# Five gather slots instead of six, start-up of the x split moved from GpSimd to VectorE, and the waits around the split rearranged

A Trainium2 kernel in raw Bass, reviewed for correctness before it was run.

## The reference

~~~python
import numpy as np
import jax
import jax.numpy as jnp
def _softmax(x, axis=-1):
    return jax.nn.softmax(x, axis=axis)
def _gelu(x):
    return jax.nn.gelu(x, approximate=True)
def _silu(x):
    return jax.nn.silu(x)
def _sigmoid(x):
    return jax.nn.sigmoid(x)
def _layernorm(x, axis=-1, eps=1e-5):
    m = jnp.mean(x, axis=axis, keepdims=True)
    v = jnp.var(x, axis=axis, keepdims=True)
    return (x - m) / jnp.sqrt(v + eps)
def _scatter_add(tgt, idx, src, axis=0):
    return tgt.at[idx].add(src)
def _segment_sum(src, seg, n):
    return jax.ops.segment_sum(src, seg, n)
kernel_name = 'mk_adj_resnorm_d1_adj_256_f7d502'
def setup_inputs(seed: int = 0):
    np.random.seed(seed)
    _w = jnp.asarray
    def _rec_inputs():
        import jax
        import jax.numpy as jnp
        _gk = jax.random.key(seed)
        x = -0.0005146 + 1 * jax.random.normal(jax.random.fold_in(_gk, 1), (8, 2048, 256), jnp.float32)
        _a = jax.random.bernoulli(jax.random.fold_in(_gk, 2), 0.00195312, (8, 2048, 2048))
        adj = _a.astype(jnp.int32)
        return x, adj
    x, adj = _rec_inputs()
    def _L0_gnn_setup():
        import jax, jax.numpy as jnp
        import numpy as np
        B, N, C, OUT, S = (4, 2048, 256, 256, 25)
        DENSITY = 0.008
        key = jax.random.key(seed)
        kA, kX, kW = jax.random.split(key, 3)
        A = jax.random.bernoulli(kA, DENSITY, (B, N, N)).astype(jnp.int32)
        X = jax.random.normal(kX, (B, N, C), dtype=jnp.float32)
        W = jax.random.normal(kW, (2 * C, OUT), dtype=jnp.float32) * np.float32(1.0 / np.sqrt(2 * C))
        b = jnp.zeros((OUT,), dtype=jnp.float32)
        return {'A': A, 'X': X, 'W': W, 'b': b}
    _L0_gnn_all = _L0_gnn_setup()
    _L0_gnn_in = {k: v for k, v in _L0_gnn_all.items() if k in ('W', 'b', )}
    del _L0_gnn_all
    return {
        "x": x,
        "adj": adj,
        "L0_gnn_W": _L0_gnn_in["W"],
        "L0_gnn_b": _L0_gnn_in["b"],
    }
def reference(x, adj, L0_gnn_W, L0_gnn_b):
    import jax
    import jax.numpy as jnp
    def _L0_gnn_ref(A, X, W, b):
        import jax, jax.numpy as jnp
        import numpy as np
        B, N, C, OUT, S = (4, 2048, 256, 256, 25)
        DENSITY = 0.008
        mask = A != 0
        neg_inf = jnp.float32(-jnp.inf)
        pri = -jnp.arange(N, dtype=jnp.float32)
        scores = jnp.where(mask, pri, neg_inf)
        vals, idx = jax.lax.top_k(scores, S)
        valid = vals > neg_inf
        feats = jax.vmap(lambda x, i: x[i])(X, idx)
        feats = jnp.where(valid[..., None], feats, neg_inf)
        agg = feats.max(axis=2)
        degree = mask.sum(axis=-1)
        agg = jnp.where((degree <= S)[..., None], jnp.maximum(agg, 0.0), agg)
        h = jnp.concatenate([X, agg], axis=-1)
        out = jax.nn.relu(jnp.einsum('bnf,fo->bno', h, W) + b)
        return out
    x = _layernorm(x + _L0_gnn_ref(adj, x, L0_gnn_W, L0_gnn_b), axis=-1)
    return x
_drawn_inputs = setup_inputs
def setup_inputs(seed=0):
    import zlib
    import numpy as np
    out = dict(_drawn_inputs(seed))
    spreads = {'L0_gnn_b': (0.0, 0.1)}
    factors = {}
    for name, (base, spread) in spreads.items():
        noise = np.random.default_rng([zlib.crc32(name.encode()), seed]).standard_normal(out[name].shape)
        drawn = base * np.exp(spread * noise) if base else spread * noise
        out[name] = jnp.asarray(drawn.astype(out[name].dtype))
    for name, factor in factors.items():
        out[name] = (out[name] * factor).astype(out[name].dtype)
    return out
~~~

## The kernel before

This version passed the check below.

~~~python
from contextlib import ExitStack
import concourse.bass as bass
from concourse import mybir
P = 128
ALU = mybir.AluOpType
ACT = mybir.ActivationFunctionType
AX_X = mybir.AxisListType.X
BF16 = mybir.dt.bfloat16
F16 = mybir.dt.float16
F32 = mybir.dt.float32
I32 = mybir.dt.int32
U32 = mybir.dt.uint32
S = 25
SLOTS = 6
WORD = 16
QUARTERS = 4
PARTS = 3
UNROLL = 4
RANKS = 32
RING = 5
EPS = 1e-5
LOWEST = -3.4028234663852886e38
TRANSPOSE, PREFIX, FETCH, EXTRAS, MERGE, PROJECT, LINEAR, NORM, SCALE, STORE = 1, 2, 3, 4, 6, 7, 8, 8, 9, 10
AHEAD = 13
LEAD = 3
WARM = 12
def graph_layer(nc, x, adj, w, b, out):
    B, N, C = x.shape
    TILES = B * N // P
    CHUNKS = N // P
    CPQ = CHUNKS // QUARTERS
    PAIRS = CHUNKS // 2
    GROUPS = N // WORD
    GPC = P // WORD
    K = 2 * C // P
    x_rows = x.rearrange("b n c -> (b n) c")
    x_tiles = x.rearrange("b (t p) c -> (b t) p c", p=P)
    adj_tiles = adj.rearrange("b (t p) m -> (b t) p m", p=P)
    out_tiles = out.rearrange("b (t p) c -> (b t) p c", p=P)
    with ExitStack() as ctx:
        def sb(name, shape, dt=F32):
            return ctx.enter_context(nc.sbuf_tensor(name, shape, dt))
        def ps(name, shape, dt=F32):
            return ctx.enter_context(nc.psum_tensor(name, shape, dt))
        def sem(name):
            return ctx.enter_context(nc.semaphore(name))
        adj_t = sb("adj_t", [P, 4, N], I32)
        sign_t = sb("sign_t", [P, 2, N], BF16)
        mask_T = sb("mask_T", [P, 4, CHUNKS, P], BF16)
        first_T = sb("first_T", [P, 4, CHUNKS, P], BF16)
        g_key = sb("g_key", [P, N], F16)
        top_words = sb("top_words", [P, 2, 8], I32)
        group_id = sb("group_id", [P, 2, 8], I32)
        bits = sb("bits", [P, 2, 8, WORD], I32)
        column = sb("column", [P, 2, 8, WORD])
        found = sb("found", [P, 2, 8, WORD])
        extras = sb("extras", [P, 4, 8])
        valid = sb("valid", [P, 4, 8])
        offset = sb("offset", [P, 2, 8])
        index = sb("index", [P, 4, 8], U32)
        gathered = sb("gathered", [P, 2, SLOTS, C])
        pair_max = sb("pair_max", [P, 2, 2, C])
        half_max = sb("half_max", [P, 2, C])
        chunk_max = sb("chunk_max", [P, 4, C])
        merged = sb("merged", [P, 2, C])
        agg = sb("agg", [P, 2, C])
        x_t = sb("x_t", [P, 4, C])
        h_T = sb("h_T", [P, 2, K, P])
        y_t = sb("y_t", [P, 4, C])
        stats = sb("stats", [P, 2, 6])
        mean_var = sb("mean_var", [P, 4, 2])
        std = sb("std", [P, 4])
        rstd = sb("rstd", [P, 4])
        shift = sb("shift", [P, 4])
        out_t = sb("out_t", [P, 2, C])
        x_parts = sb("x_parts", [P, 2 * CHUNKS, PARTS, C], BF16)
        x_ahead = sb("x_ahead", [P, 4, C])
        x_rest = sb("x_rest", [P, 2, C])
        iota_i = sb("iota_i", [P, P], I32)
        ident_f = sb("ident_f", [P, P])
        ident_b = sb("ident_b", [P, P], BF16)
        first_w = sb("first_w", [P, P], BF16)
        word_i = sb("word_i", [P, GPC], I32)
        word_a = sb("word_a", [P, GPC])
        word_b = sb("word_b", [P, GPC])
        word_w = sb("word_w", [P, GPC], BF16)
        word_less = sb("word_less", [P, GPC], BF16)
        bit_of = sb("bit_of", [P, WORD], I32)
        place = sb("place", [P, WORD])
        group_row = sb("group_row", [1, GROUPS], BF16)
        ones_b = sb("ones_b", [1, P], BF16)
        ones_b3 = sb("ones_b3", [PARTS, P], BF16)
        b_split = sb("b_split", [1, PARTS, C], BF16)
        b_rest = sb("b_rest", [1, C])
        b_parts = sb("b_parts", [PARTS, C], BF16)
        ones_col = sb("ones_col", [P, 1])
        w_t = sb("w_t", [P, K, C])
        b_row = sb("b_row", [1, C])
        eps_t = sb("eps_t", [P, 1])
        own_i = sb("own_i", [P, UNROLL], I32)
        local_i = sb("local_i", [P, UNROLL], I32)
        own_f = sb("own_f", [P, UNROLL])
        local_f = sb("local_f", [P, UNROLL])
        crowded = sb("crowded", [P, 1])
        crowded_i = sb("crowded_i", [1, 1], I32)
        descending = sb("descending", [P, N], F16)
        ranks = sb("ranks", [P, RANKS], F16)
        g_valid = sb("g_valid", [P, S])
        g_offset = sb("g_offset", [P, 2, S])
        g_index = sb("g_index", [P, S], U32)
        floor = sb("floor", [P, 1])
        from_end = sb("from_end", [P, 1])
        mask_ps = ps("mask_ps", [P, 8, P], BF16)
        prefix_ps = ps("prefix_ps", [P, CPQ, P])
        fetch_ps = ps("fetch_ps", [P, 4, 2, C])
        words_ps = ps("words_ps", [P, 512])
        h_ps = ps("h_ps", [P, K, P])
        consts_landed = sem("consts_landed")
        bias_spread = sem("bias_spread")
        pool_consts = sem("pool_consts")
        dve_consts = sem("dve_consts")
        sp_gate = sem("sp_gate")
        pool_gate = sem("pool_gate")
        dve_gate = sem("dve_gate")
        act_gate = sem("act_gate")
        pe_gate = sem("pe_gate")
        adj_landed = [sem(f"adj_landed_{r}") for r in range(4)]
        ahead_landed = [sem(f"ahead_landed_{r}") for r in range(4)]
        x_landed = [sem(f"x_landed_{r}") for r in range(4)]
        rows_landed = [sem(f"rows_landed_{r}") for r in range(2)]
        out_stored = [sem(f"out_stored_{r}") for r in range(2)]
        signed = sem("signed")
        mask_full = sem("mask_full")
        mask_ready = sem("mask_ready")
        prefix_full = sem("prefix_full")
        first_ready = sem("first_ready")
        fetch_full = sem("fetch_full")
        fetch_read = sem("fetch_read")
        words_full = sem("words_full")
        words_read = sem("words_read")
        index_ready = sem("index_ready")
        agg_ready = sem("agg_ready")
        h_full = sem("h_full")
        h_ready = sem("h_ready")
        linear_full = sem("linear_full")
        y_ready = sem("y_ready")
        var_ready = sem("var_ready")
        std_ready = sem("std_ready")
        scale_ready = sem("scale_ready")
        out_ready = sem("out_ready")
        split_done = sem("split_done")
        high_ready = sem("high_ready")
        rest_ready = sem("rest_ready")
        mid_ready = sem("mid_ready")
        dve_chain = sem("dve_chain")
        flag_summed = sem("flag_summed")
        flag_ready = sem("flag_ready")
        g_desc = sem("g_desc")
        g_adj_landed = sem("g_adj_landed")
        g_x_landed = sem("g_x_landed")
        g_adj_used = sem("g_adj_used")
        g_index_ready = sem("g_index_ready")
        g_row_landed = [sem(f"g_row_landed_{r}") for r in range(RING)]
        g_rows_free = sem("g_rows_free")
        g_agg_ready = sem("g_agg_ready")
        g_transposed = sem("g_transposed")
        g_h_ready = sem("g_h_ready")
        g_linear_ready = sem("g_linear_ready")
        g_relu_ready = sem("g_relu_ready")
        g_var_ready = sem("g_var_ready")
        g_std_ready = sem("g_std_ready")
        g_scale_ready = sem("g_scale_ready")
        g_out_ready = sem("g_out_ready")
        g_out_stored = sem("g_out_stored")
        block = ctx.enter_context(nc.Block())
        def wait(eng, s, value, gate=None):
            if isinstance(value, int):
                if value > 0:
                    eng.wait_ge(s, value)
            else:
                eng.wait_ge(s, value)
                if gate is not None:
                    eng.sem_inc(gate, 1)
        def run_steps(eng, step):
            for s in range(WARM):
                step(s, s % UNROLL)
            with eng.Fori(WARM // UNROLL, TILES // UNROLL) as g:
                for u in range(UNROLL):
                    step(g * UNROLL + u, u)
            for s in range(TILES, TILES + STORE + 1):
                step(s, s % UNROLL)
        def alive(t):
            return not isinstance(t, int) or 0 <= t < TILES
        def turn(t, u, lag, ring):
            r = (u - lag) % ring
            return r, ((t - r) // ring + 1) if isinstance(t, int) else None
        def landed(eng, sems, t, u, lag, per=16, gate=None):
            ring = len(sems)
            r = (u - lag) % ring
            if isinstance(t, int):
                eng.wait_ge(sems[r], per * (t // ring + 1))
            else:
                wait(eng, sems[r], (t - r) * (per // ring) + per, gate)
        def dram(ap, t):
            if isinstance(t, int):
                return ap[t]
            return ap[bass.ds(t, 1), :, :].rearrange("a p m -> (a p) m")
        def part_of(a, k):
            if isinstance(a, int):
                return x_parts[:, a % (2 * CHUNKS), k, :]
            return x_parts[:, bass.ds(a & (2 * CHUNKS - 1), 1), k, :].rearrange("p a f -> p (a f)")
        def load_ahead(sp, a, r):
            t = a % TILES if isinstance(a, int) else a & (TILES - 1)
            wait(sp, rest_ready, a - 3, sp_gate)
            sp.dma_start(x_ahead[:, r, :], dram(x_tiles, t)).then_inc(ahead_landed[r], 16)
        @block.sync
        def _(sp):
            def load_adj(t, r):
                wait(sp, signed, QUARTERS * (t - 3), sp_gate)
                sp.dma_start(adj_t[:, r, :], dram(adj_tiles, t)).then_inc(adj_landed[r], 16)
            for a in range(4):
                load_ahead(sp, a, a)
            load_adj(0, 0)
            sp.dma_start(w_t[:], w.rearrange("(k p) n -> p k n", p=P)).then_inc(consts_landed, 16)
            sp.dma_start(b_row[:], b.rearrange("(a n) -> a n", a=1)).then_inc(consts_landed, 16)
            for t in range(1, LEAD):
                load_adj(t, t)
            sp.wait_ge(dve_consts, 1)
            sp.dma_start(b_parts[:], b_split[:]).then_inc(bias_spread, 16)
            for a in range(4, AHEAD + 1):
                load_ahead(sp, a, a % 4)
            def step(s, u):
                t = s + LEAD
                if alive(t):
                    load_adj(t, (u + LEAD) % 4)
                a = s + AHEAD + 1
                if not isinstance(s, int) or s < TILES:
                    load_ahead(sp, a, (u + AHEAD + 1) % 4)
                t = s - (PROJECT - 2)
                if alive(t):
                    wait(sp, y_ready, t - 3, sp_gate)
                    r = (u - (PROJECT - 2)) % 4
                    sp.dma_start(x_t[:, r, :], dram(x_tiles, t)).then_inc(x_landed[r], 16)
                t = s - STORE
                if alive(t):
                    wait(sp, out_ready, t + 1, sp_gate)
                    r = (u - STORE) % 2
                    sp.dma_start(dram(out_tiles, t), out_t[:, r, :]).then_inc(out_stored[r], 16)
            for s in range(WARM):
                step(s, s % UNROLL)
            with sp.Fori(WARM // UNROLL, TILES // UNROLL - 1) as g:
                for u in range(UNROLL):
                    step(g * UNROLL + u, u)
            for s in range(TILES - UNROLL, TILES + STORE + 1):
                step(s, s % UNROLL)
            for r in range(2):
                sp.wait_ge(out_stored[r], 16 * TILES // 2)
            sp.wait_ge(flag_ready, 1)
            flag = sp.value_load(crowded_i[0:1, 0:1], min_val=0, max_val=1)
            with sp.If(flag > 0):
                with sp.Fori(0, TILES) as t:
                    wait(sp, g_adj_used, t + 1, sp_gate)
                    sp.dma_start(adj_t[:, 0, :], dram(adj_tiles, t)).then_inc(g_adj_landed, 16)
                    wait(sp, g_scale_ready, t + 1, sp_gate)
                    sp.dma_start(x_t[:, 0, :], dram(x_tiles, t)).then_inc(g_x_landed, 16)
                    wait(sp, g_out_ready, t + 1, sp_gate)
                    sp.dma_start(dram(out_tiles, t), out_t[:, 0, :]).then_inc(g_out_stored, 16)
                    wait(sp, g_out_stored, 16 * (t + 1), sp_gate)
        @block.gpsimd
        def _(pool):
            chain = [0]
            def done(ins):
                chain[0] += 1
                ins.then_inc(pool_gate, 1)
                pool.wait_ge(pool_gate, chain[0])
            G = nc.gpsimd
            G.memset(ident_f[:], 0.0).then_inc(pool_gate, 1)
            G.memset(word_a[:], 0.0).then_inc(pool_gate, 1)
            G.memset(ones_b3[:], 1.0)
            G.memset(ones_b[:], 1.0)
            G.memset(ones_col[:], 1.0)
            G.memset(crowded[:], 0.0)
            G.memset(eps_t[:], EPS)
            chain[0] = 2
            pool.wait_ge(pool_gate, 2)
            done(G.affine_select(out=ident_f[:], in_=ident_f[:], compare_op=ALU.not_equal, fill=1.0, base=0,
                                 pattern=[[-1, P]], channel_multiplier=1))
            done(G.iota(iota_i[:], [[1, P]], base=0, channel_multiplier=-1))
            done(G.iota(word_i[:], [[-WORD, GPC]], base=0, channel_multiplier=1))
            done(G.iota(bits[:, 0, 0, :], [[1, WORD]], base=0, channel_multiplier=0))
            done(G.iota(bits[:, 1, :, :], [[1, GROUPS]], base=0, channel_multiplier=0))
            done(G.iota(own_i[:], [[P, UNROLL]], base=-2 * UNROLL * P, channel_multiplier=1))
            G.drain().then_inc(pool_consts, 1)
            def rest_of(a, r):
                wait(pool, split_done, a - 1, pool_gate)
                wait(pool, high_ready, a + 1, pool_gate)
                G.tensor_tensor(x_rest[:, r % 2, :], x_ahead[:, r, :], part_of(a, 0), ALU.subtract).then_inc(rest_ready, 1)
            def low_of(a, r):
                wait(pool, mid_ready, a + 1, pool_gate)
                G.tensor_tensor(part_of(a, 2), x_rest[:, r % 2, :], part_of(a, 1), ALU.subtract).then_inc(split_done, 1)
            rest_of(0, 0)
            for a in range(AHEAD):
                if a + 1 < AHEAD:
                    rest_of(a + 1, (a + 1) % 4)
                low_of(a, a % 4)
            def step(s, u):
                if not isinstance(s, int) or s < TILES:
                    rest_of(s + AHEAD, (u + AHEAD) % 4)
                t = s - EXTRAS
                if alive(t):
                    wait(pool, index_ready, t + 1, pool_gate)
                    wait(pool, agg_ready, t - 1, pool_gate)
                    r = (u - EXTRAS) % 2
                    for j in range(SLOTS):
                        if j == SLOTS // 2 and (not isinstance(s, int) or s < TILES):
                            low_of(s + AHEAD, (u + AHEAD) % 4)
                        G.indirect_dma_start(
                            out=gathered[:, r, j, :], out_offset=None, in_=x_rows[:, :],
                            in_offset=bass.IndirectOffsetOnAxis(ap=index[:, (u - EXTRAS) % 4, j:j + 1], axis=0),
                        ).then_inc(rows_landed[r], 16)
                elif not isinstance(s, int) or s < TILES:
                    low_of(s + AHEAD, (u + AHEAD) % 4)
            run_steps(pool, step)
            pool.wait_ge(flag_ready, 1)
            flag = pool.value_load(crowded_i[0:1, 0:1], min_val=0, max_val=1)
            with pool.If(flag > 0):
                G.iota(adj_t[:, 1, :], [[-1, N]], base=N, channel_multiplier=0).then_inc(g_desc, 1)
                G.iota(own_i[:, 0:1], [[0, 1]], base=-P, channel_multiplier=1).then_inc(g_desc, 1)
                with pool.Fori(0, TILES) as t:
                    wait(pool, g_index_ready, t + 1, pool_gate)
                    for j in range(S):
                        wait(pool, g_rows_free, t * S + (j + 1), pool_gate)
                        G.indirect_dma_start(
                            out=gathered[:, 0, j % RING, :], out_offset=None, in_=x_rows[:, :],
                            in_offset=bass.IndirectOffsetOnAxis(ap=g_index[:, j:j + 1], axis=0),
                        ).then_inc(g_row_landed[j % RING], 16)
        @block.vector
        def _(dve):
            V = nc.vector
            linear = h_ps.ap().rearrange("p k n -> p (k n)")[:, 0:C]
            count = [0]
            def done(ins):
                count[0] += 1
                ins.then_inc(dve_chain, 1)
                return count[0]
            def need(n):
                dve.wait_ge(dve_chain, n)
            dve.wait_ge(pool_consts, 1)
            done(V.tensor_copy(ident_b[:], ident_f[:]))
            need(done(V.tensor_scalar(found[:, 0].rearrange("p a b -> p (a b)"), iota_i[:], 0.0, -2.0, ALU.is_gt, ALU.mult)))
            done(V.tensor_tensor(first_w[:], found[:, 0].rearrange("p a b -> p (a b)"), ident_f[:], ALU.add))
            need(done(V.tensor_scalar(bits[:, 0, 1, :], bits[:, 0, 0, :], 0, None, ALU.bitwise_and)))
            need(done(V.tensor_scalar(bits[:, 0, 1, :], bits[:, 0, 1, :], GROUPS, None, ALU.bitwise_or)))
            need(done(V.tensor_tensor(bit_of[:], bits[:, 0, 1, :], bits[:, 0, 0, :], ALU.logical_shift_left)))
            done(V.tensor_scalar(place[:], bits[:, 0, 0, :], 1.0, None, ALU.add))
            need(done(V.tensor_copy(group_row[0:1, :], bits[0:1, 1].rearrange("p a b -> p (a b)"))))
            need(done(V.tensor_copy(word_b[:], word_i[:])))
            for j in range(WORD):
                need(done(V.tensor_scalar(column[:, 0, 0, 0:GPC], word_b[:], float(j), float(GROUPS << j), ALU.is_equal, ALU.mult)))
                need(done(V.tensor_tensor(word_a[:], word_a[:], column[:, 0, 0, 0:GPC], ALU.add)))
            need(done(V.tensor_copy(word_w[:], word_a[:])))
            need(done(V.tensor_scalar(word_less[:], word_a[:], -1.0, None, ALU.mult)))
            dve.wait_ge(consts_landed, 32)
            need(done(V.tensor_copy(b_split[:, 0, :], b_row[:])))
            need(done(V.tensor_tensor(b_rest[:], b_row[:], b_split[:, 0, :], ALU.subtract)))
            need(done(V.tensor_copy(b_split[:, 1, :], b_rest[:])))
            need(done(V.tensor_tensor(b_split[:, 2, :], b_rest[:], b_split[:, 1, :], ALU.subtract)))
            dve.sem_inc(dve_consts, 1)
            def restart():
                need(count[0])
                dve.sem_clear(dve_chain)
                count[0] = 0
            restart()
            def step(s, u):
                if u == 0:
                    need(done(V.tensor_scalar(own_i[:], own_i[:], UNROLL * P, None, ALU.add)))
                    done(V.tensor_copy(own_f[:], own_i[:]))
                    need(done(V.tensor_scalar(local_i[:], own_i[:], N - 1, None, ALU.bitwise_and)))
                    need(done(V.tensor_scalar(local_f[:], local_i[:], 1.0, None, ALU.add)))
                fetch, words, merge, norm, scale = s - FETCH, s - EXTRAS, s - MERGE, s - NORM, s - SCALE
                f4, e4, e2, m4, m2 = (u - FETCH) % 4, (u - EXTRAS) % 4, (u - EXTRAS) % 2, (u - MERGE) % 4, (u - MERGE) % 2
                n4, n2, s4 = (u - NORM) % 4, (u - NORM) % 2, (u - SCALE) % 4
                f2 = (u - FETCH) % 2
                step_of = {}
                def chunk_pair(i):
                    if alive(fetch):
                        wait(dve, fetch_full, PAIRS * fetch + (i + 1))
                        to, new = pair_max[:, i % 2], fetch_ps[:, i % 4]
                        if i == 0:
                            ins = V.tensor_scalar(to, new, 0.0, None, ALU.max)
                        else:
                            wait(dve, fetch_read, PAIRS * fetch + i)
                            ins = V.tensor_tensor(to, new, pair_max[:, (i - 1) % 2], ALU.max)
                        ins.then_inc(fetch_read, 1)
                def merge_slot(j):
                    if alive(merge) and j < SLOTS:
                        if j == 0:
                            landed(dve, rows_landed, merge, u, MERGE, per=16 * SLOTS)
                        else:
                            need(step_of["merge", j - 1])
                        have = chunk_max[:, m4, :] if j == 0 else merged[:, (j - 1) % 2, :]
                        to = agg[:, m2, :] if j == SLOTS - 1 else merged[:, j % 2, :]
                        ins = V.scalar_tensor_tensor(to, gathered[:, m2, j, :], valid[:, m4, j:j + 1], have, ALU.mult, ALU.max)
                        if j == SLOTS - 1:
                            ins.then_inc(agg_ready, 1)
                        else:
                            step_of["merge", j] = done(ins)
                chunk_pair(0)
                if alive(words):
                    wait(dve, words_full, words + 1, dve_gate)
                    V.max(top_words[:, e2, :], words_ps[:, 0:GROUPS]).then_inc(words_read, 1)
                merge_slot(0)
                chunk_pair(1)
                if alive(words):
                    wait(dve, words_read, words + 1)
                    a = done(V.tensor_scalar(group_id[:, e2, :], top_words[:, e2, :], GROUPS - 1, None, ALU.bitwise_and))
                    done(V.tensor_tensor(bits[:, e2], top_words[:, e2, :].unsqueeze(2).to_broadcast([P, 8, WORD]),
                                         bit_of[:].unsqueeze(1).to_broadcast([P, 8, WORD]), ALU.bitwise_and))
                merge_slot(1)
                if alive(words):
                    need(a)
                    c = done(V.scalar_tensor_tensor(column[:, e2], group_id[:, e2, :].unsqueeze(2).to_broadcast([P, 8, WORD]),
                                                    float(WORD), place[:].unsqueeze(1).to_broadcast([P, 8, WORD]),
                                                    ALU.mult, ALU.add))
                chunk_pair(2)
                merge_slot(2)
                if alive(words):
                    need(c)
                    f = done(V.scalar_tensor_tensor(found[:, e2], bits[:, e2], 0.0, column[:, e2], ALU.is_gt, ALU.mult))
                chunk_pair(3)
                if alive(words):
                    need(f)
                    e = done(V.max(extras[:, e4, :], found[:, e2].rearrange("p a b -> p (a b)")))
                if alive(norm):
                    wait(dve, linear_full, norm + 1)
                    V.scalar_tensor_tensor(y_t[:, n4, :], linear, 0.0, x_t[:, n4, :], ALU.max, ALU.add).then_inc(y_ready, 1)
                chunk_pair(4)
                if alive(words):
                    need(e)
                    v = done(V.tensor_scalar(valid[:, e4, :], extras[:, e4, :], 0.0, None, ALU.is_gt))
                    done(V.tensor_tensor(crowded[:], crowded[:], extras[:, e4, SLOTS:SLOTS + 1], ALU.max))
                merge_slot(3)
                if alive(words):
                    need(v)
                    o = done(V.scalar_tensor_tensor(offset[:, e2, :], extras[:, e4, :], local_f[:, u:u + 1],
                                                    valid[:, e4, :], ALU.subtract, ALU.mult))
                chunk_pair(5)
                if alive(words):
                    need(o)
                    V.tensor_scalar(index[:, e4, :], offset[:, e2, :], own_f[:, u:u + 1], None, ALU.add).then_inc(index_ready, 1)
                merge_slot(4)
                if alive(norm):
                    wait(dve, y_ready, norm + 1)
                    n = done(V.bn_stats(stats[:, n2, :], y_t[:, n4, :]))
                chunk_pair(6)
                merge_slot(5)
                if alive(norm):
                    need(n)
                    V.bn_aggr(mean_var[:, n4, :], stats[:, n2, :]).then_inc(var_ready, 1)
                if alive(scale):
                    wait(dve, std_ready, scale + 1)
                    r = done(V.reciprocal(rstd[:, s4:s4 + 1], std[:, s4:s4 + 1]))
                chunk_pair(7)
                if alive(scale):
                    need(r)
                    V.scalar_tensor_tensor(shift[:, s4:s4 + 1], mean_var[:, s4, 0:1], -1.0, rstd[:, s4:s4 + 1],
                                           ALU.mult, ALU.mult).then_inc(scale_ready, 1)
                if alive(fetch):
                    last = pair_max[:, (PAIRS - 1) % 2]
                    wait(dve, fetch_read, PAIRS * (fetch + 1))
                    done(V.tensor_tensor(chunk_max[:, f4, :], last[:, 0, :], last[:, 1, :], ALU.max))
                if u == UNROLL - 1:
                    restart()
            run_steps(dve, step)
            restart()
            dve.sem_inc(flag_summed, 1)
            dve.wait_ge(flag_summed, 2)
            V.tensor_scalar(crowded_i[:], words_ps[0:1, 0:1], 0.0, None, ALU.is_gt).then_inc(flag_ready, 1)
            dve.wait_ge(flag_ready, 1)
            flag = dve.value_load(crowded_i[0:1, 0:1], min_val=0, max_val=1)
            with dve.If(flag > 0):
                key = g_key[:]
                own, local = own_i[:, 0:1], local_i[:, 0:1]
                dve.wait_ge(g_desc, 2)
                need(done(V.tensor_copy(descending[:], adj_t[:, 1, :])))
                dve.sem_inc(g_adj_used, 1)
                dve.sem_inc(g_scale_ready, 1)
                dve.sem_inc(g_rows_free, RING)
                with dve.Fori(0, TILES) as t:
                    dve.sem_clear(dve_chain)
                    count[0] = 0
                    need(done(V.tensor_scalar(own, own, P, None, ALU.add)))
                    need(done(V.tensor_copy(own_f[:, 0:1], own)))
                    need(done(V.tensor_scalar(local, own, N - 1, None, ALU.bitwise_and)))
                    need(done(V.tensor_scalar(from_end[:], local, -1.0, float(N), ALU.mult, ALU.add)))
                    wait(dve, g_adj_landed, 16 * (t + 1))
                    need(done(V.scalar_tensor_tensor(key, adj_t[:, 0, :], 0.0, descending[:], ALU.not_equal, ALU.mult)))
                    dve.sem_inc(g_adj_used, 1)
                    for r in range(0, RANKS, 8):
                        need(done(V.max(ranks[:, r:r + 8], key)))
                        if r + 8 < RANKS:
                            need(done(V.match_replace(key, ranks[:, r:r + 8], key, 0.0)))
                    need(done(V.tensor_scalar(g_valid[:], ranks[:, 0:S], 0.0, None, ALU.is_gt)))
                    need(done(V.tensor_scalar(g_offset[:, 0], ranks[:, 0:S], -1.0, from_end[:, 0:1], ALU.mult, ALU.add)))
                    need(done(V.tensor_tensor(g_offset[:, 1], g_offset[:, 0], g_valid[:], ALU.mult)))
                    need(done(V.tensor_scalar(g_index[:], g_offset[:, 1], own_f[:, 0:1], None, ALU.add)))
                    dve.sem_inc(g_index_ready, 1)
                    need(done(V.tensor_scalar(floor[:], ranks[:, S:S + 1], 0.0, LOWEST, ALU.is_gt, ALU.mult)))
                    for j in range(S):
                        wait(dve, g_row_landed[j % RING], t * (16 * S // RING) + 16 * (j // RING + 1))
                        if j == 0:
                            need(done(V.tensor_scalar(agg[:, 0, :], gathered[:, 0, 0, :], g_valid[:, 0:1], floor[:, 0:1],
                                                      ALU.mult, ALU.max)))
                        else:
                            need(done(V.scalar_tensor_tensor(agg[:, 0, :], gathered[:, 0, j % RING, :], g_valid[:, j:j + 1],
                                                             agg[:, 0, :], ALU.mult, ALU.max)))
                        dve.sem_inc(g_rows_free, 1)
                    dve.sem_inc(g_agg_ready, 1)
                    wait(dve, g_relu_ready, t + 1)
                    need(done(V.tensor_tensor(y_t[:, 0, :], half_max[:, 0, :], x_t[:, 0, :], ALU.add)))
                    need(done(V.bn_stats(stats[:, 0, :], y_t[:, 0, :])))
                    need(done(V.bn_aggr(mean_var[:, 0, :], stats[:, 0, :])))
                    dve.sem_inc(g_var_ready, 1)
                    wait(dve, g_std_ready, t + 1)
                    need(done(V.reciprocal(rstd[:, 0:1], std[:, 0:1])))
                    need(done(V.scalar_tensor_tensor(shift[:, 0:1], mean_var[:, 0, 0:1], -1.0, rstd[:, 0:1], ALU.mult, ALU.mult)))
                    dve.sem_inc(g_scale_ready, 1)
        @block.tensor
        def _(pe):
            T = nc.tensor
            pe.wait_ge(pool_consts, 1)
            pe.wait_ge(dve_consts, 1)
            pe.wait_ge(consts_landed, 32)
            pe.wait_ge(bias_spread, 16)
            linear = h_ps.ap().rearrange("p k n -> p (k n)")[:, 0:C]
            def step(s, u):
                t = s - FETCH
                if isinstance(t, int):
                    step_in(s, u, t // CHUNKS % 2)
                else:
                    with pe.If((t & CHUNKS) == 0):
                        step_in(s, u, 0)
                    with pe.Else():
                        step_in(s, u, 1)
            def step_in(s, u, half):
                t = s - EXTRAS
                if alive(t):
                    r4 = (u - EXTRAS) % 4
                    wait(pe, words_read, t)
                    for c in range(CHUNKS):
                        word = words_ps[:, c * GPC:(c + 1) * GPC]
                        T.matmul(word, mask_T[:, r4, c, :], word_w[:], start=(c == 0), stop=False, skip_group_check=True)
                        T.matmul(word, first_T[:, r4, c, :], word_less[:], start=False, stop=False, skip_group_check=True)
                    T.matmul(words_ps[:, 0:GROUPS], ones_b[0:1, :], group_row[0:1, :], start=False, stop=True,
                             skip_group_check=True).then_inc(words_full, 1)
                for q in range(QUARTERS):
                    t = s - FETCH
                    if alive(t):
                        if q == 0:
                            wait(pe, split_done, (t // CHUNKS + 1 if isinstance(t, int) else (t >> 4) + 1) * CHUNKS, pe_gate)
                        wait(pe, first_ready, QUARTERS * t + (q + 1), pe_gate)
                        for i in range(2 * q, 2 * q + 2):
                            wait(pe, fetch_read, PAIRS * t + (i - 3))
                            for c in range(2 * i, 2 * i + 2):
                                for k in range(PARTS):
                                    last = T.matmul(fetch_ps[:, i % 4, c % 2, :], first_T[:, (u - FETCH) % 4, c, :],
                                                    x_parts[:, half * CHUNKS + c, k, :], start=(k == 0), stop=(k == PARTS - 1))
                            last.then_inc(fetch_full, 1)
                    t = s - TRANSPOSE
                    if alive(t):
                        wait(pe, signed, QUARTERS * t + (q + 1), pe_gate)
                        wait(pe, mask_ready, QUARTERS * t + q)
                        for c in range(q * CPQ, (q + 1) * CPQ):
                            last = T.transpose(mask_ps[:, c - q * CPQ, :], sign_t[:, (u - TRANSPOSE) % 2, c * P:(c + 1) * P], ident_b[:])
                        last.then_inc(mask_full, 1)
                    t = s - PREFIX
                    if alive(t):
                        wait(pe, first_ready, QUARTERS * t + q, pe_gate)
                        wait(pe, mask_ready, QUARTERS * t + (q + 1))
                        T.matmul(prefix_ps[:], first_w[:], mask_T[:, (u - PREFIX) % 4, q * CPQ:(q + 1) * CPQ, :],
                                 start=True, stop=True).then_inc(prefix_full, 1)
                    t = s - PROJECT
                    if alive(t) and q == 2:
                        r4, r2 = (u - PROJECT) % 4, (u - PROJECT) % 2
                        landed(pe, x_landed, t, u, PROJECT, gate=pe_gate)
                        wait(pe, y_ready, t, pe_gate)
                        wait(pe, agg_ready, t + 1, pe_gate)
                        for k in range(K):
                            src = x_t[:, r4, :] if k < K // 2 else agg[:, r2, :]
                            c = (k % (K // 2)) * P
                            last = T.transpose(h_ps[:, k, :], src[:, c:c + P], ident_f[:])
                        last.then_inc(h_full, 1)
                    t = s - LINEAR
                    if alive(t) and q == 0:
                        wait(pe, h_ready, t + 1, pe_gate)
                        for k in range(K):
                            T.matmul(linear, h_T[:, (u - LINEAR) % 2, k, :], w_t[:, k, :], start=(k == 0), stop=False)
                        T.matmul(linear, ones_b3[:], b_parts[:], start=False, stop=True).then_inc(linear_full, 1)
            run_steps(pe, step)
            pe.wait_ge(flag_summed, 1)
            T.matmul(words_ps[0:1, 0:1], crowded[:, 0:1], ones_col[:, 0:1], start=True, stop=True).then_inc(flag_summed, 1)
            pe.wait_ge(flag_ready, 1)
            flag = pe.value_load(crowded_i[0:1, 0:1], min_val=0, max_val=1)
            with pe.If(flag > 0):
                with pe.Fori(0, TILES) as t:
                    wait(pe, g_x_landed, 16 * (t + 1), pe_gate)
                    wait(pe, g_agg_ready, t + 1, pe_gate)
                    for k in range(K):
                        src = x_t[:, 0, :] if k < K // 2 else agg[:, 0, :]
                        c = (k % (K // 2)) * P
                        last = T.transpose(h_ps[:, k, :], src[:, c:c + P], ident_f[:])
                    last.then_inc(g_transposed, 1)
                    wait(pe, g_h_ready, t + 1, pe_gate)
                    for k in range(K):
                        T.matmul(linear, h_T[:, 0, k, :], w_t[:, k, :], start=(k == 0), stop=False)
                    T.matmul(linear, ones_b3[:], b_parts[:], start=False, stop=True).then_inc(g_linear_ready, 1)
        @block.scalar
        def _(act):
            A = nc.scalar
            act.wait_ge(pool_consts, 1)
            linear = h_ps.ap().rearrange("p k n -> p (k n)")[:, 0:C]
            def high_of(a, r):
                landed(act, ahead_landed, a, r, 0, gate=act_gate)
                if not isinstance(a, int) or a >= 2 * CHUNKS:
                    wait(act, fetch_full, PAIRS * (a - CHUNKS), act_gate)
                A.copy(part_of(a, 0), x_ahead[:, r, :]).then_inc(high_ready, 1)
            def mid_of(a, r):
                wait(act, rest_ready, a + 1, act_gate)
                A.copy(part_of(a, 1), x_rest[:, r % 2, :]).then_inc(mid_ready, 1)
            high_of(0, 0)
            for a in range(AHEAD):
                if a + 1 < AHEAD:
                    high_of(a + 1, (a + 1) % 4)
                mid_of(a, a % 4)
            def step(s, u):
                for q in range(QUARTERS):
                    t = s
                    if alive(t):
                        if q == 0:
                            wait(act, mask_full, QUARTERS * (t - 1), act_gate)
                            landed(act, adj_landed, t, u, 0)
                        part = slice(q * (N // QUARTERS), (q + 1) * (N // QUARTERS))
                        A.activation(sign_t[:, u % 2, part], adj_t[:, u % 4, part], ACT.Sign).then_inc(signed, 1)
                    if not isinstance(s, int) or s < TILES:
                        if q == 0:
                            high_of(s + AHEAD, (u + AHEAD) % 4)
                        if q == 2:
                            mid_of(s + AHEAD, (u + AHEAD) % 4)
                    t = s - TRANSPOSE
                    if alive(t):
                        if q == 0:
                            wait(act, words_full, t - 3, act_gate)
                        wait(act, mask_full, QUARTERS * t + (q + 1))
                        A.activation(mask_T[:, (u - TRANSPOSE) % 4, q * CPQ:(q + 1) * CPQ, :], mask_ps[:, 0:CPQ, :],
                                     ACT.Abs).then_inc(mask_ready, 1)
                    t = s - PREFIX
                    if alive(t):
                        wait(act, prefix_full, QUARTERS * t + (q + 1))
                        A.activation(first_T[:, (u - PREFIX) % 4, q * CPQ:(q + 1) * CPQ, :], prefix_ps[:],
                                     ACT.Relu).then_inc(first_ready, 1)
                    t = s - PROJECT
                    if alive(t) and q == 3:
                        wait(act, h_full, t + 1)
                        A.copy(h_T[:, (u - PROJECT) % 2], h_ps[:]).then_inc(h_ready, 1)
                t = s - NORM
                if alive(t):
                    r4 = (u - NORM) % 4
                    wait(act, var_ready, t + 1)
                    A.activation(std[:, r4:r4 + 1], mean_var[:, r4, 1:2], ACT.Sqrt, bias=eps_t[:, 0:1]).then_inc(std_ready, 1)
                t = s - SCALE
                if alive(t):
                    r4, r2 = (u - SCALE) % 4, (u - SCALE) % 2
                    if not isinstance(t, int):
                        wait(act, out_stored[r2], (t - r2) * 8)
                    elif t >= 2:
                        act.wait_ge(out_stored[r2], 16 * (t // 2))
                    wait(act, scale_ready, t + 1)
                    A.activation(out_t[:, r2, :], y_t[:, r4, :], ACT.Identity, bias=shift[:, r4:r4 + 1],
                                 scale=rstd[:, r4:r4 + 1]).then_inc(out_ready, 1)
            run_steps(act, step)
            act.wait_ge(flag_ready, 1)
            flag = act.value_load(crowded_i[0:1, 0:1], min_val=0, max_val=1)
            with act.If(flag > 0):
                for r in range(2):
                    act.wait_ge(out_stored[r], 16 * TILES // 2)
                with act.Fori(0, TILES) as t:
                    wait(act, g_transposed, t + 1)
                    A.copy(h_T[:, 0], h_ps[:]).then_inc(g_h_ready, 1)
                    wait(act, g_linear_ready, t + 1)
                    A.activation(half_max[:, 0, :], linear, ACT.Relu).then_inc(g_relu_ready, 1)
                    wait(act, g_var_ready, t + 1)
                    A.activation(std[:, 0:1], mean_var[:, 0, 1:2], ACT.Sqrt, bias=eps_t[:, 0:1]).then_inc(g_std_ready, 1)
                    wait(act, g_scale_ready, t + 2)
                    A.activation(out_t[:, 0, :], y_t[:, 0, :], ACT.Identity, bias=shift[:, 0:1],
                                 scale=rstd[:, 0:1]).then_inc(g_out_ready, 1)
_INS = ["x", "adj", "L0_gnn_W", "L0_gnn_b"]
def kernel(**inputs):
    import numpy as _np
    import concourse.bacc as _bacc
    from concourse import mybir as _mybir
    from concourse.bass_utils import run_bass_kernel_spmd as _run
    nc = _bacc.Bacc("TRN2", target_bir_lowering=False, num_devices=1)
    arrays, args = {}, []
    for name in _INS:
        a = _np.ascontiguousarray(inputs[name])
        arrays[f"in_{name}"] = a
        args.append(nc.dram_tensor(f"in_{name}", a.shape, _mybir.dt.from_np(a.dtype), kind="ExternalInput").ap())
    shape = inputs["x"].shape
    args.append(nc.dram_tensor("out_0", shape, _mybir.dt.float32, kind="ExternalOutput").ap())
    graph_layer(nc, *args)
    r = _run(nc, [arrays], core_ids=[0])
    return r.results[0]["out_0"]
~~~

## The change

The change shortens start-up and the steady step. The subtractions that split the first thirteen chunks of `x` into three bf16 parts run on VectorE, which is idle then and faster at elementwise work, and GpSimd takes over from chunk 13. The first fetches on PE wait per quarter instead of for all sixteen chunks, and ScalarE makes the middle part one quarter earlier. Each row now gathers five extra neighbours instead of six, and rows with more still raise `crowded` and go to the general path.

~~~diff
--- before.py
+++ after.py
@@ -10,9 +10,9 @@
 F32 = mybir.dt.float32
 I32 = mybir.dt.int32
 U32 = mybir.dt.uint32
 S = 25
-SLOTS = 6
+SLOTS = 5
 WORD = 16
 QUARTERS = 4
 PARTS = 3
 UNROLL = 4
@@ -208,8 +208,17 @@
         def part_of(a, k):
             if isinstance(a, int):
                 return x_parts[:, a % (2 * CHUNKS), k, :]
             return x_parts[:, bass.ds(a & (2 * CHUNKS - 1), 1), k, :].rearrange("p a f -> p (a f)")
+        def rest_of(eng, a, r):
+            gate = pool_gate if eng is nc.gpsimd else None
+            wait(eng, split_done, a - 1, gate)
+            wait(eng, high_ready, a + 1, gate)
+            eng.tensor_tensor(x_rest[:, r % 2, :], x_ahead[:, r, :], part_of(a, 0), ALU.subtract).then_inc(rest_ready, 1)
+        def low_of(eng, a, r):
+            gate = pool_gate if eng is nc.gpsimd else None
+            wait(eng, mid_ready, a + 1, gate)
+            eng.tensor_tensor(part_of(a, 2), x_rest[:, r % 2, :], part_of(a, 1), ALU.subtract).then_inc(split_done, 1)
         def load_ahead(sp, a, r):
             t = a % TILES if isinstance(a, int) else a & (TILES - 1)
             wait(sp, rest_ready, a - 3, sp_gate)
             sp.dma_start(x_ahead[:, r, :], dram(x_tiles, t)).then_inc(ahead_landed[r], 16)
@@ -290,37 +299,22 @@
             done(G.iota(bits[:, 0, 0, :], [[1, WORD]], base=0, channel_multiplier=0))
             done(G.iota(bits[:, 1, :, :], [[1, GROUPS]], base=0, channel_multiplier=0))
             done(G.iota(own_i[:], [[P, UNROLL]], base=-2 * UNROLL * P, channel_multiplier=1))
             G.drain().then_inc(pool_consts, 1)
-            def rest_of(a, r):
-                wait(pool, split_done, a - 1, pool_gate)
-                wait(pool, high_ready, a + 1, pool_gate)
-                G.tensor_tensor(x_rest[:, r % 2, :], x_ahead[:, r, :], part_of(a, 0), ALU.subtract).then_inc(rest_ready, 1)
-            def low_of(a, r):
-                wait(pool, mid_ready, a + 1, pool_gate)
-                G.tensor_tensor(part_of(a, 2), x_rest[:, r % 2, :], part_of(a, 1), ALU.subtract).then_inc(split_done, 1)
-            rest_of(0, 0)
-            for a in range(AHEAD):
-                if a + 1 < AHEAD:
-                    rest_of(a + 1, (a + 1) % 4)
-                low_of(a, a % 4)
             def step(s, u):
                 if not isinstance(s, int) or s < TILES:
-                    rest_of(s + AHEAD, (u + AHEAD) % 4)
+                    rest_of(nc.gpsimd, s + AHEAD, (u + AHEAD) % 4)
+                    low_of(nc.gpsimd, s + AHEAD, (u + AHEAD) % 4)
                 t = s - EXTRAS
                 if alive(t):
                     wait(pool, index_ready, t + 1, pool_gate)
                     wait(pool, agg_ready, t - 1, pool_gate)
                     r = (u - EXTRAS) % 2
                     for j in range(SLOTS):
-                        if j == SLOTS // 2 and (not isinstance(s, int) or s < TILES):
-                            low_of(s + AHEAD, (u + AHEAD) % 4)
                         G.indirect_dma_start(
                             out=gathered[:, r, j, :], out_offset=None, in_=x_rows[:, :],
                             in_offset=bass.IndirectOffsetOnAxis(ap=index[:, (u - EXTRAS) % 4, j:j + 1], axis=0),
                         ).then_inc(rows_landed[r], 16)
-                elif not isinstance(s, int) or s < TILES:
-                    low_of(s + AHEAD, (u + AHEAD) % 4)
             run_steps(pool, step)
             pool.wait_ge(flag_ready, 1)
             flag = pool.value_load(crowded_i[0:1, 0:1], min_val=0, max_val=1)
             with pool.If(flag > 0):
@@ -370,8 +364,13 @@
                 need(count[0])
                 dve.sem_clear(dve_chain)
                 count[0] = 0
             restart()
+            rest_of(nc.vector, 0, 0)
+            for a in range(AHEAD):
+                if a + 1 < AHEAD:
+                    rest_of(nc.vector, a + 1, (a + 1) % 4)
+                low_of(nc.vector, a, a % 4)
             def step(s, u):
                 if u == 0:
                     need(done(V.tensor_scalar(own_i[:], own_i[:], UNROLL * P, None, ALU.add)))
                     done(V.tensor_copy(own_f[:], own_i[:]))
@@ -555,10 +554,12 @@
                              skip_group_check=True).then_inc(words_full, 1)
                 for q in range(QUARTERS):
                     t = s - FETCH
                     if alive(t):
-                        if q == 0:
-                            wait(pe, split_done, (t // CHUNKS + 1 if isinstance(t, int) else (t >> 4) + 1) * CHUNKS, pe_gate)
+                        if isinstance(t, int):
+                            wait(pe, split_done, t // CHUNKS * CHUNKS + (q + 1) * CPQ)
+                        elif q == 0:
+                            wait(pe, split_done, ((t >> 4) + 1) * CHUNKS, pe_gate)
                         wait(pe, first_ready, QUARTERS * t + (q + 1), pe_gate)
                         for i in range(2 * q, 2 * q + 2):
                             wait(pe, fetch_read, PAIRS * t + (i - 3))
                             for c in range(2 * i, 2 * i + 2):
@@ -643,9 +644,9 @@
                         A.activation(sign_t[:, u % 2, part], adj_t[:, u % 4, part], ACT.Sign).then_inc(signed, 1)
                     if not isinstance(s, int) or s < TILES:
                         if q == 0:
                             high_of(s + AHEAD, (u + AHEAD) % 4)
-                        if q == 2:
+                        if q == 1:
                             mid_of(s + AHEAD, (u + AHEAD) % 4)
                     t = s - TRANSPOSE
                     if alive(t):
                         if q == 0:
~~~

## The check

The check is the build for the chip, then a run in the instruction-level simulator with its race detector on. The run must end, and the outputs must be finite and agree with the reference within bounds. The ways it can end:

A. it passes
B. a data race: two accesses to the same memory (SBUF, PSUM or DRAM) that nothing orders, a PSUM bank conflict among them
C. a semaphore race: a wait that different increments can meet, or an increment or clear that is not ordered with a wait and can change what the wait sees
D. deadlock or hang: instructions wait on each other for ever, whether the build finds the cycle, the simulator stops, or the run times out
E. NaN or inf turns up in an output or on the way
F. wrong values: finite, but they differ from the reference by more than the check allows
G. a read of memory that was never written or still holds another tile's data, or an access out of bounds
H. the build refuses the kernel: no space, an operand or instruction that the hardware rules do not allow, or a check of the builder such as low-precision accumulation
I. the chip stops the program with an error

## The review, before the run

**Shared semaphores of the split (highest risk).** `rest_ready` and `split_done` used to be incremented by GpSimd alone. Now VectorE makes increments 1 to 13 of each (a = 0..12) and GpSimd makes the rest (a ≥ 13). A count names a chunk only if the engines' increments are ordered at the handover.

- `rest_ready`: GpSimd's `rest_of(13)` waits `split_done >= 12`, which needs VectorE's `low_of(11)`. VectorE issues `rest_of(12)` before `low_of(11)`, so with in-order completion increment 13 precedes increment 14. This one is safe.
- `split_done`: GpSimd's `low_of(13)` waits only `mid_ready >= 14`.
  - ScalarE's `mid_of(13)` waits `rest_ready >= 14`, which GpSimd's own `rest_of(13)` supplies after `split_done >= 12`.
  - Nothing in that chain includes VectorE's `low_of(12)`. VectorE's 13th increment and GpSimd's first are therefore unordered.

The next wait uses exactly that count. In step 1, GpSimd's `rest_of(14)` executes `wait(eng, split_done, a - 1, gate)`, that is `split_done >= 13`. Twelve increments from VectorE plus GpSimd's own `low_of(13)` already make 13, so either increment can meet it.

What the wait should protect is `x_rest[:, 0]`. VectorE's `low_of(12)` reads it and GpSimd's `rest_of(14)` writes it. The other wait, `high_ready >= 15`, comes from ScalarE step 1. That follows signs, `mid_of(13)` and `load_ahead(14)` (`rest_ready >= 11`), and none of these follows `low_of(12)`.

In practice `low_of(12)` probably runs first, since ScalarE issues `mid_of(12)` well before `mid_of(13)`. No program edge says so. The old single-engine code had no such ambiguity.

**PE waits.** For t = 0 the waits are 4, 8, 12, 16. Up to 12 only VectorE can have contributed. 16 can be reached without `low_of(12)`: 12 from VectorE plus 13, 14, 15 and 16 from GpSimd. The data read at q = 3 is still protected, because i = 6 waits `fetch_read >= 3`, and VectorE reaches that after its prologue. The count itself remains ambiguous. In the loop, t = 16m needs 16m + 16 splits, which GpSimd step s − 1 supplies. The tail needs at most 128 of 141.

**Deadlock.** VectorE's prologue follows `dve_consts`, so `b_parts` and `load_ahead(4..)` can proceed. Of the semaphores for the constants, ScalarE needs only `pool_consts`. In steady state ScalarE step s, q = 1 waits for GpSimd step s `rest_of`. That follows step s − 1 gathers, then VectorE step s − 1, then PE step s − 1 and ScalarE step s − 1. No cycle was found.

**Slots.** `merge_slot(5)` is guarded by `j < SLOTS`, and j = 4 now writes `agg`. `per=16 * SLOTS` is 80, the loop slope is 40 per tile, and five DMAs add 80. `gathered` has five slots, exactly `RING = 5`. Gather reuse is held by `agg_ready`.

**Crowded path.** The flag reads `extras[:, e4, 5]`, six or more extras. With a mean of 0.25 edges per 128-column chunk this is about 7e-5 per row, roughly one row expected in 16384. The general path may well run. It is unchanged and should give right values, but costs simulated time.

**Other buffers.** `x_ahead` reuse waits `rest_ready >= a - 3`, which the safe handover covers. `x_parts` reuse is held by `fetch_full` in `high_of`. PSUM use is unchanged.

**VectorE operands.** Both `tensor_tensor` inputs start at partition 0, so the quadrant hazard in the Trainium skill's "VectorE: DVE Perf Modes" does not arise. Dtypes and rounding points are unchanged. `eng is nc.gpsimd` chooses the gate only for dynamic waits.

**Least trusted place:** `split_done` at the 13/14 handover, waited on by GpSimd's `rest_of(14)`. A happens-before detector should object to the count before it objects to the write of `x_rest`.

Chances: A 30%, B 10%, C 50%, D 4%, E 1%, F 2%, G 1%, H 1%, I 1%.

Forecast: C

## The result

The version failed with a semaphore race.

~~~text
SemaphoreRace: Pool (I-457) waits for semaphore $144 split_done >= 13, which can be met by DVE (I-1295) (incremented it to 13) and also by Pool (I-455) (incremented it to 14): on hardware the wait may pass after either.
~~~

## The repair

A later version passed the same check. Against the failing version:

~~~diff
--- before.py
+++ after.py
@@ -300,6 +300,7 @@
             done(G.iota(bits[:, 1, :, :], [[1, GROUPS]], base=0, channel_multiplier=0))
             done(G.iota(own_i[:], [[P, UNROLL]], base=-2 * UNROLL * P, channel_multiplier=1))
             G.drain().then_inc(pool_consts, 1)
+            pool.wait_ge(split_done, AHEAD)
             def step(s, u):
                 if not isinstance(s, int) or s < TILES:
                     rest_of(nc.gpsimd, s + AHEAD, (u + AHEAD) % 4)
~~~

## Why

**The fault.** After the change, `split_done` has two producers. VectorE's prologue, `for a in range(AHEAD):` with `low_of(nc.vector, a, a % 4)`, increments it 13 times, for a = 0 to 12. GpSimd's step takes over at a = 13 with `low_of(nc.gpsimd, s + AHEAD, (u + AHEAD) % 4)`. The counter has no memory of which engine added to it, and in the failing version nothing orders VectorE's last increment before GpSimd's first.

**Which instructions the message names.** On GpSimd, `split_done` is waited on only in `rest_of`, by `wait(eng, split_done, a - 1, gate)`. The value 13 means a = 14, which is `rest_of` in step 1 (s + AHEAD = 14). VectorE's 13th increment is `low_of` for a = 12. GpSimd's only `split_done` increment before step 1 is `low_of` for a = 13, in step 0. In the simulated order VectorE brought the count to 13 and GpSimd to 14.

**Why the two are unordered.**
- GpSimd's `low_of` for 13 waits `mid_ready >= 14`.
- ScalarE's `mid_of(13)`, which supplies that, waits `rest_ready >= 14`.
- The 14th `rest_ready` increment is GpSimd's own `rest_of` for 13, which waits `split_done >= 12` and `high_ready >= 14`.
- `split_done >= 12` reaches back only to VectorE's `low_of` for 11.

VectorE's `low_of` for 12 is the next split instruction on that engine, and nothing in the chain waits for it. Twelve VectorE increments plus GpSimd's one also make 13, so the wait can pass after either increment.

**What the wait protects.** `x_rest` has two slots, chosen by `r % 2`. Chunks 12 and 14 both use slot 0: `low_of` for 12 reads it on VectorE and `rest_of` for 14 writes it on GpSimd. The wait for 13 is meant to keep the write behind the read. If GpSimd's own increment meets it, it does not. In the version before, one engine made all these increments in program order, so 13 could only mean that chunk 12 was finished.

**The repair.** Its single line, `pool.wait_ge(split_done, AHEAD)`, stands before GpSimd's steps.
- At that point GpSimd has not incremented `split_done`, so all 13 counts must come from VectorE, and only `low_of` for 12 supplies the last.
- Every GpSimd increment is now after VectorE's 13th. When `rest_of` for 14 waits for 13, `low_of` for 12 has finished, so the write of slot 0 follows the read.
- PE's wait for 16 in the first fetch did not need it. Before that wait PE has passed `fetch_read >= 1` for i = 4, which VectorE supplies after its prologue, so all 13 VectorE increments are already counted and GpSimd's third completes the 16.

This cures the missing order; it does not merely silence the check. It adds no cycle: VectorE's prologue needs `split_done` from itself, `high_ready` and `mid_ready` from ScalarE's prologue, and through ScalarE its own `rest_ready` and loads from SP that wait on `rest_ready`. None of these needs a GpSimd step. The later version passed, which agrees.

No line of the repair is unrelated, because there is only one. `SLOTS = 5`, the per-quarter PE waits and `q == 1` in ScalarE all remain in the version that passed.

**What is not settled.** The run does not show whether the checker would also have reported the write of `x_rest` or PE's wait for 16. It does not show any order in which values went wrong.

## On a chip

It could do harm in principle: if VectorE's `low_of` for chunk 12 were late enough, GpSimd could overwrite `x_rest` slot 0 before it was read, and the third bf16 part of chunk 12 would be wrong. It is unlikely, because GpSimd's `rest_of` for 14 also waits `high_ready >= 15`, which ScalarE supplies only after its step-0 work. This rests on the code and on the tool's remark that on hardware the wait may pass after either increment; no chip run is shown.

## The review in hindsight

The review was right in both cause and letter. The deciding step was to treat the handover as a question of order between two producers and to trace what GpSimd's first increment depends on: "Nothing in that chain includes VectorE's `low_of(12)`." It then did the sum at the next wait: "Twelve increments from VectorE plus GpSimd's own `low_of(13)` already make 13". The tool message names that wait, that value and those two engines.

It also separated the two shared semaphores correctly. `rest_ready` passes safely, because VectorE issues `rest_of(12)` before the `low_of(11)` that GpSimd waits for. `split_done` does not. Both remain shared in the repaired version, which passed.

Its closing expectation, that the count would be objected to before the write of `x_rest`, agrees with the first error printed. Its claim that PE's wait for 16 can be reached without `low_of(12)` does not hold: PE first waits `fetch_read >= 1` for i = 4, at q = 2, and VectorE supplies that after its prologue. No run shows that wait reported.

## What to carry to other kernels

When work that increments a semaphore is divided between two engines, find the first increment of the new producer and trace its waits back to the last increment of the old one. If the chain stops one item short, a count can be met by the wrong engine, even though the totals are right. Check each shared semaphore on its own, since here one handed over safely and the other did not. Trace the waiter's own earlier waits too, since they may already cover the old producer, as PE's do here. In the passing version, a wait by the new producer for the old one's full count, placed before its first increment, orders the handover of `split_done`.
